# A change to a kernel

A Trainium2 kernel in raw Bass. Each change is traced through the code before it is run; then its result is given, and at the end why.

## The inputs

The reference program's inputs, by name, type and shape:

~~~text
x: float32 [16, 256, 256]
ctx_1024: float32 [16, 256, 256]
L0_xattn_Wi: float32 [256, 256]
L0_xattn_bi: float32 [256]
L0_xattn_Wg: float32 [256, 256]
L0_xattn_bg: float32 [256]
L0_xattn_A: float32 [256, 256]
L0_xattn_Bm: float32 [256, 256]
L0_xattn_Wo: float32 [256, 256]
L0_xattn_bo: float32 [256]
L0_xattn_decay: float32 [1, 16, 1]
L0_ffn_w_gate: float32 [1024, 256]
L0_ffn_w_up: float32 [1024, 256]
L0_ffn_w_down: float32 [256, 1024]
~~~

## The kernel

This version passes the check below. Parts that the changes do not touch are left out, as marked.

~~~python
from contextlib import ExitStack
import concourse.bass as bass
from concourse import mybir
F32 = mybir.dt.float32
BF16 = mybir.dt.bfloat16
ALU = mybir.AluOpType
ACT = mybir.ActivationFunctionType
AX = mybir.AxisListType
P = 128
BATCH, SEQ, DIM, INNER = 16, 256, 256, 1024
STEPS = P // BATCH
TILES = SEQ // STEPS
KB = DIM // P
JB = INNER // P
HALF = INNER // 2
LAST = STEPS - 1
LN_EPS = 1e-5
CLIP = 1e-5
QMAX = 127.0
MAGIC = 12582912.0
FIRST_PHASE, FIRST_STEADY, FIRST_DRAINING, END_PHASE = -3, 5, TILES - 3, TILES + 3
def gated_recurrence_ffn(nc, x, ctx_t, wi, bi, wg, bg, a, bm, wo, bo, decay, w_gate, w_up, w_down, out):
    with ExitStack() as stack:
        def sb(name, shape, dt=F32):
            return stack.enter_context(nc.sbuf_tensor(name, shape, dt))
        def pair(name, shape, dt=F32):
            return [sb(f"{name}{n}", shape, dt) for n in range(2)]
        def bank(name, dt=F32):
            return stack.enter_context(nc.psum_tensor(name, [P, 2048 // (4 if dt == F32 else 2)], dt))
        def sem(name):
            return stack.enter_context(nc.semaphore(name))
        def sems(name, n):
            return [sem(f"{name}{k}") for k in range(n)]
        wi_sb, wg_sb, a_sb, bm_sb, wo_sb = (sb(n, [P, KB, DIM]) for n in ("wi_sb", "wg_sb", "a_sb", "bm_sb", "wo_sb"))
        bi_sb, bg_sb, decay_sb = (sb(n, [P, KB]) for n in ("bi_sb", "bg_sb", "decay_sb"))
        bo_sb = sb("bo_sb", [P, DIM])
        w_f32 = [sb(f"w_f32_{m}", [P, 2 * INNER]) for m in range(3)]
        w_q = [sb(f"w_q_{m}", [P, 2 * INNER], BF16) for m in range(3)]
        wgate_q, wup_q = (w_q[m][:, :].rearrange("p (k n) -> p k n", k=KB) for m in range(2))
        wdown_q = w_q[2][:, :].rearrange("p (j n) -> p j n", j=JB)
        abs_junk = sb("abs_junk", [P, 2 * INNER])
        w_abs_sum, w_mean, w_scale = (sb(n, [P, 3]) for n in ("w_abs_sum", "w_mean", "w_scale"))
        ident = sb("ident", [P, P])
        ident_bf = sb("ident_bf", [P, P], BF16)
        ones = sb("ones", [P, P])
# ... lines 46 to 50 left out
        r_run = sb("r_run", [P, KB, BATCH, STEPS + 1])
        stats1, mv1, var1, rstd1 = sb("stats1", [P, 6]), sb("mv1", [P, 2]), sb("var1", [P, 1]), sb("rstd1", [P, 1])
        xn = pair("xn", [P, DIM])
        ret = sb("ret", [P, KB, STEPS, BATCH])
        inp = sb("inp", [P, KB, P])
        gate = pair("gate", [P, KB, STEPS, BATCH])
        cand = pair("cand", [P, KB, STEPS, BATCH])
        kept = sb("kept", [P, KB, BATCH])
        blend = sb("blend", [P, KB, BATCH])
        state = pair("state", [P, KB, STEPS, BATCH])
        x_res = pair("x_res", [P, DIM])
        x2 = pair("x2", [P, DIM])
        stats2, mv2, var2, rstd2 = sb("stats2", [P, 6]), sb("mv2", [P, 2]), sb("var2", [P, 1]), sb("rstd2", [P, 1])
# ... lines 64 to 67 left out
        gu_step = pair("gu_step", [P, 2])
        sig = sb("sig", [P, INNER])
        h = sb("h", [P, INNER])
        h_max, h_clip, h_inv, h_scale, = (sb(n, [P, 1]) for n in ("h_max", "h_clip", "h_inv", "h_scale"))
        d_step = pair("d_step", [P, 1])
        h_round = sb("h_round", [P, INNER])
        hq = sb("hq", [P, INNER], BF16)
        hq_t = sb("hq_t", [P, JB, P], BF16)
        x_out = pair("x_out", [P, DIM])
        z_bank = [bank(f"z_bank{n}") for n in range(2)]
        front, back = bank("front"), bank("back")
        g_bank, u_bank = [bank(f"g_bank{n}") for n in range(2)], [bank(f"u_bank{n}") for n in range(2)]
        z = [zb[:, 0:DIM].rearrange("p (k t b) -> p k t b", k=KB, b=BATCH) for zb in z_bank]
        xn_t = front[:, 0:DIM].rearrange("p (k t b) -> p k t b", k=KB, b=BATCH)
        inp_ps = front[:, DIM:2 * DIM].rearrange("p (k n) -> p k n", k=KB)
        gate_ps = front[:, 0:DIM].rearrange("p (k n) -> p k n", k=KB)
        h_t = front[:, :].bitcast(BF16).rearrange("p (j n) -> p j n", j=JB)
        wo_ps = back[:, 0:DIM]
        y_t = back[:, DIM:2 * DIM].rearrange("p (k n) -> p k n", k=KB)
        down_ps = back[:, 0:DIM]
        attn_w = sems("attn_w", 5)
        small_w = sem("small_w")
        ffn_w = sems("ffn_w", 3)
        x_loaded, ctx_loaded, res_loaded, stored = (sems(n, 2) for n in ("x_loaded", "ctx_loaded", "res_loaded", "stored"))
        pool_const, ident_zero, ident_done, mask_zero, mask_done, state_zero = (
            sem(n) for n in ("pool_const", "ident_zero", "ident_done", "mask_zero", "mask_done", "state_zero"))
        w_summed, w_totalled, w_meaned, w_scaled, w_rounded, w_clamped, w_ready = (
            sem(n) for n in ("w_summed", "w_totalled", "w_meaned", "w_scaled", "w_rounded", "w_clamped", "w_ready"))
        squared, carried, scanned = sem("squared"), sem("carried"), sem("scanned")
        stats1_done, mv1_done, var1_done, rstd1_done, xn_done = (
            sem(n) for n in ("stats1_done", "mv1_done", "var1_done", "rstd1_done", "xn_done"))
        xn_t_done, ret_done, wi_done, inp_done, wg_done, gate_done, cand_done, bm_done = (
            sem(n) for n in ("xn_t_done", "ret_done", "wi_done", "inp_done", "wg_done", "gate_done", "cand_done", "bm_done"))
        kept_done, blend_done, z_done, state_done = (
            sems(n, STEPS) for n in ("kept_done", "blend_done", "z_done", "state_done"))
        bo_added, wo_done, x2_done, stats2_done, mv2_done, var2_done, rstd2_done = (
            sem(n) for n in ("bo_added", "wo_done", "x2_done", "stats2_done", "mv2_done", "var2_done", "rstd2_done"))
        y_done, y_max_done, y_step_done, y_scale_done, gu_step_done, y_round_done, y_t_done, yq_t_done = (
            sem(n) for n in ("y_done", "y_max_done", "y_step_done", "y_scale_done", "gu_step_done", "y_round_done",
                             "y_t_done", "yq_t_done"))
        gu_done, sig_done, silu_done, h_done = (sems(n, 2) for n in ("gu_done", "sig_done", "silu_done", "h_done"))
        h_max_done, h_clip_done, h_inv_done, h_scale_done, d_step_done, h_round_done, hq_done = (
            sem(n) for n in ("h_max_done", "h_clip_done", "h_inv_done", "h_scale_done", "d_step_done", "h_round_done",
                             "hq_done"))
        h_t_done, hq_t_done, down_done, out_done = (sem(n) for n in ("h_t_done", "hq_t_done", "down_done", "out_done"))
        def active(tile):
            base, off = tile
            return not isinstance(base, int) or 0 <= base + off < TILES
        def after(eng, semaphore, tile, back_by=0):
            base, off = tile
            count = base + (off + 1 - back_by)
            if not isinstance(count, int) or count > 0:
                eng.wait_ge(semaphore, count)
# ... lines 121 to 126 left out
        def phases(eng, phase):
            for p in range(FIRST_PHASE, FIRST_STEADY):
                phase(0, p)
            with eng.Fori(FIRST_STEADY + 1, FIRST_DRAINING, 2) as i:
                phase(i, -1)
                phase(i, 0)
            for p in range(FIRST_DRAINING, END_PHASE):
                phase(0, p)
# ... lines 135 to 145 left out
            def phase(base, off):
                early, now, stored_tile = (base, off + 3), (base, off), (base, off - 3)
                if active(early):
                    load_front(early)
                if active(now):
                    after(sp, x2_done, now, 2)
                    sp.dma_start(x_res[off % 2][:, :], x[base + off, :, :]).then_inc(res_loaded[off % 2], 16)
                if active(stored_tile):
                    after(sp, out_done, stored_tile)
                    sp.dma_start(out[base + (off - 3), :, :], x_out[(off - 3) % 2][:, :]).then_inc(
                        stored[(off - 3) % 2], 16)
# ... lines 157 to 201 left out
        def _(act):
# ... lines 203 to 213 left out
            def cast_weights():
                for m in range(3):
                    act.wait_ge(w_clamped, m + 1)
                    nc.scalar.activation(w_q[m][:, :], w_f32[m][:, :], ACT.Copy, bias=-MAGIC).then_inc(w_ready, 1)
            def inp_half(tile, k):
                nc.scalar.activation(inp[:, k, :], inp_ps[:, k, :], ACT.Identity, bias=bi_sb[:, k:k + 1])
            def phase(base, off):
                b = off % 2
                front_tile, now, back_tile, h_tile = (base, off + 1), (base, off), (base, off - 1), (base, off - 2)
                if isinstance(base, int) and off == -1:
                    sum_weights()
                if isinstance(base, int) and off == 0:
                    cast_weights()
                for s in range(STEPS):
                    if active(now):
                        if s == 0:
                            after(act, wo_done, now, 2)
                        after(act, z_done[s], now)
                        nc.scalar.activation(state[b][:, :, s, :], z[b][:, :, s, :],
                                             ACT.Tanh).then_inc(state_done[s], 1)
                    if s == 0 and active(h_tile):
                        after(act, gu_done[1], h_tile)
                        after(act, silu_done[1], h_tile, 1)
                        nc.scalar.activation(sig[:, HALF:], g_bank[1][:, :], ACT.Sigmoid,
                                             scale=gu_step[b][:, 0:1]).then_inc(sig_done[1], 1)
                    if s == 2 and active(front_tile):
                        after(act, wi_done, front_tile)
                        after(act, cand_done, front_tile, 1)
                        after(act, bm_done, front_tile, 1)
                        nc.scalar.activation(inp[:, 0, :], inp_ps[:, 0, :], ACT.Identity, bias=bi_sb[:, 0:1])
                        nc.scalar.activation(inp[:, 1, :], inp_ps[:, 1, :], ACT.Identity,
                                             bias=bi_sb[:, 1:2]).then_inc(inp_done, 1)
                    if s == 3 and active(front_tile):
                        after(act, wg_done, front_tile)
                        after(act, kept_done[LAST], front_tile, 2)
                        g = gate[1 - b][:, :, :, :].rearrange("p k t b -> p k (t b)")
                        nc.scalar.activation(g[:, 0, :], gate_ps[:, 0, :], ACT.Sigmoid, bias=bg_sb[:, 0:1])
                        nc.scalar.activation(g[:, 1, :], gate_ps[:, 1, :], ACT.Sigmoid,
                                             bias=bg_sb[:, 1:2]).then_inc(gate_done, 1)
                    if s == 4 and active(back_tile):
                        after(act, y_t_done, back_tile)
                        after(act, gu_done[1], back_tile, 1)
                        nc.scalar.activation(yq_t[:, :, :], y_t[:, :, :], ACT.Copy, bias=-MAGIC).then_inc(yq_t_done, 1)
                    if s == 4 and active(h_tile):
                        after(act, h_scale_done, h_tile)
                        after(act, hq_done, h_tile, 1)
                        nc.scalar.activation(h_round[:, :], h[:, :], ACT.Copy, bias=MAGIC,
                                             scale=h_scale[:, 0:1]).then_inc(h_round_done, 1)
                    if s == 6 and active(back_tile):
                        after(act, gu_done[0], back_tile)
                        after(act, gu_step_done, back_tile)
                        after(act, silu_done[0], back_tile, 1)
                        nc.scalar.activation(sig[:, 0:HALF], g_bank[0][:, :], ACT.Sigmoid,
                                             scale=gu_step[1 - b][:, 0:1]).then_inc(sig_done[0], 1)
                    if s == 7 and active(h_tile):
                        after(act, h_t_done, h_tile)
                        after(act, down_done, h_tile, 1)
                        nc.scalar.copy(hq_t[:, :, :], h_t[:, :, :]).then_inc(hq_t_done, 1)
            act.wait_ge(small_w, 64)
            phases(act, phase)
        @block.vector
        def _(dve):
# ... lines 276 to 285 left out
                                            decay_sb[:, k:k + 1], None, ALU.mult).then_inc(mask_done, 1)
                dve.wait_ge(mask_done, KB)
                dve.wait_ge(state_zero, 2)
            def quantise_weights():
                dve.wait_ge(w_totalled, 1)
                nc.vector.tensor_scalar(w_mean[:, :], front[:, 0:3], 1.0 / (DIM * INNER), CLIP, ALU.mult,
                                        ALU.max).then_inc(w_meaned, 1)
                dve.wait_ge(w_meaned, 1)
                nc.vector.reciprocal(w_scale[:, :], w_mean[:, :]).then_inc(w_scaled, 1)
                dve.wait_ge(w_scaled, 1)
                for m in range(3):
                    nc.vector.tensor_scalar(w_f32[m][:, :], w_f32[m][:, :], w_scale[:, m:m + 1], MAGIC, ALU.mult,
                                            ALU.add).then_inc(w_rounded, 1)
                for m in range(3):
                    dve.wait_ge(w_rounded, m + 1)
                    nc.vector.tensor_scalar(w_f32[m][:, :], w_f32[m][:, :], MAGIC - 1.0, MAGIC + 1.0, ALU.max,
                                            ALU.min).then_inc(w_clamped, 1)
            def recur(tile, s):
                base, off = tile
                b = off % 2
                if s == 0:
                    after(dve, cand_done, tile)
                    after(dve, gate_done, tile)
                    after(dve, state_done[LAST], tile, 1)
                    before = state[1 - b][:, :, LAST, :]
                else:
                    after(dve, state_done[s - 1], tile)
                    before = state[b][:, :, s - 1, :]
                nc.vector.tensor_tensor(kept[:, :, :], gate[b][:, :, s, :], before, ALU.mult).then_inc(kept_done[s], 1)
                after(dve, kept_done[s], tile)
                nc.vector.tensor_tensor(blend[:, :, :], kept[:, :, :], cand[b][:, :, s, :],
                                        ALU.add).then_inc(blend_done[s], 1)
            def silu_half(tile, n, step):
                after(dve, sig_done[n], tile)
                if n == 0:
                    after(dve, h_round_done, tile, 1)
                nc.vector.scalar_tensor_tensor(h[:, n * HALF:(n + 1) * HALF], g_bank[n][:, :], step[:, 0:1],
                                               sig[:, n * HALF:(n + 1) * HALF], ALU.mult,
                                               ALU.mult).then_inc(silu_done[n], 1)
            def up_half(tile, n):
                after(dve, silu_done[n], tile)
                nc.vector.tensor_tensor(h[:, n * HALF:(n + 1) * HALF], h[:, n * HALF:(n + 1) * HALF], u_bank[n][:, :],
                                        ALU.mult).then_inc(h_done[n], 1)
            def phase(base, off):
# ... lines 330 to 332 left out
                for s in range(STEPS):
# ... lines 334 to 339 left out
                        nc.vector.scalar_tensor_tensor(x_out[1 - b][:, :], down_ps, d_step[1 - b][:, :], x2[1 - b][:, :],
                                                       ALU.mult, ALU.add).then_inc(out_done, 1)
                    if s == 0 and active(h_tile):
                        up_half(h_tile, 0)
                    if s == 1 and active(front_tile):
                        after(dve, xn_t_done, front_tile)
                        after(dve, scanned, front_tile)
                        after(dve, wi_done, front_tile, 1)
                        nc.vector.tensor_tensor(ret[:, :, :, :], xn_t,
                                                r_run[:, :, :, 1:STEPS + 1].rearrange("p k b t -> p k t b"),
                                                ALU.mult).then_inc(ret_done, 1)
                    if s == 1 and active(h_tile):
                        silu_half(h_tile, 1, gu_step[b])
                    if s == 2 and active(back_tile):
                        after(dve, wo_done, back_tile)
                        after(dve, bo_added, back_tile)
                        after(dve, out_done, back_tile, 2)
                        nc.vector.tensor_tensor(x2[1 - b][:, :], wo_ps, x_res[1 - b][:, :], ALU.add).then_inc(x2_done, 1)
                        after(dve, x2_done, back_tile)
                        nc.vector.bn_stats(stats2[:, :], x2[1 - b][:, :]).then_inc(stats2_done, 1)
                        after(dve, stats2_done, back_tile)
                    if s == 2 and active(h_tile):
                        up_half(h_tile, 1)
                    if s == 2 and active(back_tile):
                        nc.vector.bn_aggr(mv2[:, :], stats2[:, :]).then_inc(mv2_done, 1)
                    if s == 3 and active(h_tile):
                        after(dve, h_done[0], h_tile)
                        after(dve, h_done[1], h_tile)
                        nc.vector.tensor_reduce(h_max[:, :], h[:, :], AX.X, ALU.max,
# ... lines 369 to 377 left out
                        after(dve, h_round_done, h_tile, 1)
                        nc.vector.tensor_scalar(h_scale[:, :], h_inv[:, :], QMAX, gu_step[b][:, 1:2], ALU.mult,
                                                ALU.mult).then_inc(h_scale_done, 1)
                    if s == 4 and active(back_tile):
                        after(dve, rstd2_done, back_tile)
                        nc.vector.tensor_scalar(y[:, :], x2[1 - b][:, :], mv2[:, 0:1], rstd2[:, :], ALU.subtract,
                                                ALU.mult).then_inc(y_done, 1)
# ... lines 385 to 395 left out
                        after(dve, y_t_done, back_tile, 1)
                        nc.vector.tensor_scalar(y_round[:, :], y[:, :], y_scale[:, :], MAGIC, ALU.mult,
                                                ALU.add).then_inc(y_round_done, 1)
                    if s == 5 and active(front_tile):
                        after(dve, gate_done, front_tile)
                        after(dve, inp_done, front_tile)
                        after(dve, blend_done[LAST], front_tile, 2)
                        nc.vector.scalar_tensor_tensor(
                            cand[1 - b][:, :, :, :].rearrange("p k t b -> p (k t b)"),
                            gate[1 - b][:, :, :, :].rearrange("p k t b -> p (k t b)"), 1.0,
                            inp[:, :, :].rearrange("p k n -> p (k n)"), ALU.subtract, ALU.mult,
                            reverse0=True).then_inc(cand_done, 1)
                    if s == 5 and active(h_tile):
                        after(dve, h_round_done, h_tile)
                        after(dve, h_t_done, h_tile, 1)
                        nc.vector.tensor_scalar(hq[:, :], h_round[:, :], -MAGIC, None, ALU.add).then_inc(hq_done, 1)
                    if s == 6 and active(norm_tile):
                        after_dma(dve, x_loaded, norm_tile)
                        nc.vector.bn_stats(stats1[:, :], x_in[b][:, :]).then_inc(stats1_done, 1)
                        if isinstance(base, int) and off == -2:
# ... lines 416 to 426 left out
                            decay_mask[:, :, :, :].rearrange("p k b t -> p (k b t)"),
                            scan_in[:, :, :, :].rearrange("p k b t -> p (k b t)"), 0.0, ALU.mult,
                            ALU.add).then_inc(scanned, 1)
                    if s == 7 and active(norm_tile):
                        after(dve, rstd1_done, norm_tile)
                        after(dve, xn_t_done, norm_tile, 2)
                        nc.vector.tensor_scalar(xn[b][:, :], x_in[b][:, :], mv1[:, 0:1], rstd1[:, :], ALU.subtract,
                                                ALU.mult).then_inc(xn_done, 1)
                    if s == 7 and active(back_tile):
                        silu_half(back_tile, 0, gu_step[1 - b])
                if isinstance(base, int) and off == -1:
                    quantise_weights()
            phases(dve, phase)
        @block.tensor
        def _(pe):
            def product(out_ps, weights, moving, done):
                for n in range(KB):
                    for k in range(KB):
                        last = nc.tensor.matmul(out_ps[:, n, :], weights[:, k, n * P:(n + 1) * P], moving[:, k, :],
                                                start=(k == 0), stop=(k == KB - 1))
                last.then_inc(done, 1)
            def gate_up(tile, n):
                for weights, ps in ((wgate_q, g_bank[n]), (wup_q, u_bank[n])):
                    for k in range(KB):
                        last = nc.tensor.matmul(ps[:, :], yq_t[:, k, :], weights[:, k, n * HALF:(n + 1) * HALF],
                                                start=(k == 0), stop=(k == KB - 1))
                last.then_inc(gu_done[n], 1)
            def phase(base, off):
                b = off % 2
                static = isinstance(base, int)
                now, front_tile = (base, off), (base, off + 1)
                back_tile, h_tile, last_tile = (base, off - 1), (base, off - 2), (base, off - 3)
                for s in range(STEPS):
                    if active(now):
                        after(pe, blend_done[s], now)
                        for n in range(KB):
                            for k in range(KB):
                                last = nc.tensor.matmul(z[b][:, n, s, :], a_sb[:, k, n * P:(n + 1) * P], blend[:, k, :],
                                                        start=False, stop=True, skip_group_check=True)
                        last.then_inc(z_done[s], 1)
                    if s == 0 and active(front_tile):
                        after(pe, xn_done, front_tile)
                        after(pe, hq_t_done, last_tile)
                        for k in range(KB):
                            last = nc.tensor.transpose(front[:, k * P:(k + 1) * P], xn[1 - b][:, k * P:(k + 1) * P],
                                                       ident[:, :])
                        last.then_inc(xn_t_done, 1)
                    if s == 1 and active(back_tile):
                        if static and off == 1:
                            pe.wait_ge(attn_w[4], 16)
# ... lines 477 to 481 left out
                                                    stop=(k == KB - 1))
                        last.then_inc(wo_done, 1)
                    if s == 2 and active(front_tile):
                        after(pe, ret_done, front_tile)
                        product(inp_ps, wi_sb, ret[:, :, :, :].rearrange("p k t b -> p k (t b)"), wi_done)
                    if s == 3 and active(front_tile):
                        after(pe, inp_done, front_tile)
                        product(gate_ps, wg_sb, inp, wg_done)
                    if s == 4 and active(back_tile):
                        after(pe, y_round_done, back_tile)
                        for k in range(KB):
                            last = nc.tensor.transpose(y_t[:, k, :], y_round[:, k * P:(k + 1) * P], ident[:, :])
                        last.then_inc(y_t_done, 1)
                    if s == 4 and active(front_tile):
                        after(pe, state_done[LAST], front_tile, 2)
                        for n in range(KB):
                            for k in range(KB):
                                last = nc.tensor.matmul(z_bank[1 - b][:, n * P:(n + 1) * P],
                                                        bm_sb[:, k, n * P:(n + 1) * P], inp[:, k, :],
                                                        start=(n == 0 and k == 0), stop=True, skip_group_check=True)
                        last.then_inc(bm_done, 1)
                    if s == 5 and active(back_tile):
                        if static and off == 1:
                            pe.wait_ge(w_ready, 3)
                        after(pe, yq_t_done, back_tile)
                        after(pe, h_done[0], back_tile, 1)
                        gate_up(back_tile, 0)
                    if s == 6 and active(h_tile):
                        after(pe, hq_done, h_tile)
                        after(pe, gate_done, front_tile if active(front_tile) else (0, TILES - 1))
                        for j in range(JB):
                            last = nc.tensor.transpose(h_t[:, j, :], hq[:, j * P:(j + 1) * P], ident_bf[:, :])
                        last.then_inc(h_t_done, 1)
                    if s == 6 and active(back_tile):
                        after(pe, h_done[1], back_tile, 1)
                        gate_up(back_tile, 1)
# ... lines 518 to 523 left out
                        last.then_inc(down_done, 1)
                if static and off == -1:
                    pe.wait_ge(w_summed, 3)
                    pe.wait_ge(gate_done, 1)
                    nc.tensor.matmul(front[:, 0:3], ones[:, :], w_abs_sum[:, :], start=True,
                                     stop=True).then_inc(w_totalled, 1)
                if static and off == 0:
                    pass
            pe.wait_ge(ident_done, 1)
            for n in range(4):
                pe.wait_ge(attn_w[n], 16)
            phases(pe, phase)
_INS = ["x", "ctx_t", "wi", "bi", "wg", "bg", "a", "bm", "wo", "bo", "decay", "w_gate", "w_up", "w_down"]
def kernel(x, ctx_1024, L0_xattn_Wi, L0_xattn_bi, L0_xattn_Wg, L0_xattn_bg, L0_xattn_A, L0_xattn_Bm, L0_xattn_Wo,
# ... lines 538 to 542 left out
    def by_feature(v):
        return np.ascontiguousarray(np.asarray(v).reshape(KB, P).T)
# ... lines 545 to 561 left out
    args = [nc.dram_tensor(n, arrays[n].shape, _mybir.dt.from_np(arrays[n].dtype), kind="ExternalInput").ap()
            for n in _INS]
    args.append(nc.dram_tensor("out", (TILES, P, DIM), _mybir.dt.float32, kind="ExternalOutput").ap())
# ... lines 565 to 568 left out
~~~

## The check

Each version is built for the chip and then run in the instruction-level simulator with its race detector on. The run must end, and the outputs must be finite and agree with the reference within bounds. A version can fail by a data race, a semaphore race, a deadlock, NaN or inf, wrong values, a read of memory that it has not written, or a refusal by the build. The simulator fills memory that was never written with NaN and refuses most reads of bytes that still belong to an earlier tile. The race detector takes semaphore waits and drains, with what follows from them, as order. Queue order serves between TensorE's matmuls and transposes, except in the row-tile case below; on another engine it does not order a compute instruction's write after an earlier compute instruction's read, whatever the distance. It also counts as data races, when nothing orders them, two engines on one PSUM bank and 32-partition quadrant, reads included; two matmuls from different row tiles of one tiling mode into one bank and quadrant; and two Pool instructions in which different Q7 cores both read or both write the same 16 partitions, the cores being counted from each operand's start partition. A wait on an engine's compute instruction covers its earlier compute instructions. Most reads of SBUF or PSUM bytes last written under another tensor's name are refused, padding included.

## Change 1, to the kernel above

~~~diff
--- before.py
+++ after.py
@@ -3,6 +3,7 @@
 from concourse import mybir
 F32 = mybir.dt.float32
 BF16 = mybir.dt.bfloat16
+F16 = mybir.dt.float16
 ALU = mybir.AluOpType
 ACT = mybir.ActivationFunctionType
 AX = mybir.AxisListType
@@ -17,6 +18,8 @@
 LN_EPS = 1e-5
 CLIP = 1e-5
 QMAX = 127.0
+KEPT_UNIT = 4096.0
+A_PARTS = 3
 MAGIC = 12582912.0
 FIRST_PHASE, FIRST_STEADY, FIRST_DRAINING, END_PHASE = -3, 5, TILES - 3, TILES + 3
 def gated_recurrence_ffn(nc, x, ctx_t, wi, bi, wg, bg, a, bm, wo, bo, decay, w_gate, w_up, w_down, out):
@@ -34,6 +37,8 @@
         wi_sb, wg_sb, a_sb, bm_sb, wo_sb = (sb(n, [P, KB, DIM]) for n in ("wi_sb", "wg_sb", "a_sb", "bm_sb", "wo_sb"))
         bi_sb, bg_sb, decay_sb = (sb(n, [P, KB]) for n in ("bi_sb", "bg_sb", "decay_sb"))
         bo_sb = sb("bo_sb", [P, DIM])
+        a_part = [sb(f"a_part{n}", [P, KB, DIM], BF16) for n in range(A_PARTS)]
+        a_rest = [sb(f"a_rest{n}", [P, KB, DIM]) for n in range(A_PARTS)]
         w_f32 = [sb(f"w_f32_{m}", [P, 2 * INNER]) for m in range(3)]
         w_q = [sb(f"w_q_{m}", [P, 2 * INNER], BF16) for m in range(3)]
         wgate_q, wup_q = (w_q[m][:, :].rearrange("p (k n) -> p k n", k=KB) for m in range(2))
@@ -54,9 +59,9 @@
         ret = sb("ret", [P, KB, STEPS, BATCH])
         inp = sb("inp", [P, KB, P])
         gate = pair("gate", [P, KB, STEPS, BATCH])
-        cand = pair("cand", [P, KB, STEPS, BATCH])
+        cand = sb("cand", [P, KB, P])
         kept = sb("kept", [P, KB, BATCH])
-        blend = sb("blend", [P, KB, BATCH])
+        kept_hi, kept_lo = sb("kept_hi", [P, KB, BATCH], F16), sb("kept_lo", [P, KB, BATCH], F16)
         state = pair("state", [P, KB, STEPS, BATCH])
         x_res = pair("x_res", [P, DIM])
         x2 = pair("x2", [P, DIM])
@@ -91,15 +96,16 @@
         x_loaded, ctx_loaded, res_loaded, stored = (sems(n, 2) for n in ("x_loaded", "ctx_loaded", "res_loaded", "stored"))
         pool_const, ident_zero, ident_done, mask_zero, mask_done, state_zero = (
             sem(n) for n in ("pool_const", "ident_zero", "ident_done", "mask_zero", "mask_done", "state_zero"))
+        a_scaled, a_part_done, a_rest_done = sem("a_scaled"), sem("a_part_done"), sem("a_rest_done")
         w_summed, w_totalled, w_meaned, w_scaled, w_rounded, w_clamped, w_ready = (
             sem(n) for n in ("w_summed", "w_totalled", "w_meaned", "w_scaled", "w_rounded", "w_clamped", "w_ready"))
         squared, carried, scanned = sem("squared"), sem("carried"), sem("scanned")
         stats1_done, mv1_done, var1_done, rstd1_done, xn_done = (
             sem(n) for n in ("stats1_done", "mv1_done", "var1_done", "rstd1_done", "xn_done"))
-        xn_t_done, ret_done, wi_done, inp_done, wg_done, gate_done, cand_done, bm_done = (
-            sem(n) for n in ("xn_t_done", "ret_done", "wi_done", "inp_done", "wg_done", "gate_done", "cand_done", "bm_done"))
-        kept_done, blend_done, z_done, state_done = (
-            sems(n, STEPS) for n in ("kept_done", "blend_done", "z_done", "state_done"))
+        xn_t_done, ret_done, wi_done, inp_done, wg_done, gate_done, cand_done, bm_done, ac_done = (
+            sem(n) for n in ("xn_t_done", "ret_done", "wi_done", "inp_done", "wg_done", "gate_done", "cand_done", "bm_done", "ac_done"))
+        hi_done, kept_done, lo_done, z_done, state_done = (
+            sems(n, STEPS) for n in ("hi_done", "kept_done", "lo_done", "z_done", "state_done"))
         bo_added, wo_done, x2_done, stats2_done, mv2_done, var2_done, rstd2_done = (
             sem(n) for n in ("bo_added", "wo_done", "x2_done", "stats2_done", "mv2_done", "var2_done", "rstd2_done"))
         y_done, y_max_done, y_step_done, y_scale_done, gu_step_done, y_round_done, y_t_done, yq_t_done = (
@@ -215,8 +221,6 @@
                 for m in range(3):
                     act.wait_ge(w_clamped, m + 1)
                     nc.scalar.activation(w_q[m][:, :], w_f32[m][:, :], ACT.Copy, bias=-MAGIC).then_inc(w_ready, 1)
-            def inp_half(tile, k):
-                nc.scalar.activation(inp[:, k, :], inp_ps[:, k, :], ACT.Identity, bias=bi_sb[:, k:k + 1])
             def phase(base, off):
                 b = off % 2
                 front_tile, now, back_tile, h_tile = (base, off + 1), (base, off), (base, off - 1), (base, off - 2)
@@ -231,18 +235,18 @@
                         after(act, z_done[s], now)
                         nc.scalar.activation(state[b][:, :, s, :], z[b][:, :, s, :],
                                              ACT.Tanh).then_inc(state_done[s], 1)
-                    if s == 0 and active(h_tile):
-                        after(act, gu_done[1], h_tile)
-                        after(act, silu_done[1], h_tile, 1)
-                        nc.scalar.activation(sig[:, HALF:], g_bank[1][:, :], ACT.Sigmoid,
-                                             scale=gu_step[b][:, 0:1]).then_inc(sig_done[1], 1)
-                    if s == 2 and active(front_tile):
+                    if s == 1 and active(front_tile):
                         after(act, wi_done, front_tile)
                         after(act, cand_done, front_tile, 1)
                         after(act, bm_done, front_tile, 1)
                         nc.scalar.activation(inp[:, 0, :], inp_ps[:, 0, :], ACT.Identity, bias=bi_sb[:, 0:1])
                         nc.scalar.activation(inp[:, 1, :], inp_ps[:, 1, :], ACT.Identity,
                                              bias=bi_sb[:, 1:2]).then_inc(inp_done, 1)
+                    if s == 2 and active(h_tile):
+                        after(act, h_scale_done, h_tile)
+                        after(act, hq_done, h_tile, 1)
+                        nc.scalar.activation(h_round[:, :], h[:, :], ACT.Copy, bias=MAGIC,
+                                             scale=h_scale[:, 0:1]).then_inc(h_round_done, 1)
                     if s == 3 and active(front_tile):
                         after(act, wg_done, front_tile)
                         after(act, kept_done[LAST], front_tile, 2)
@@ -254,21 +258,17 @@
                         after(act, y_t_done, back_tile)
                         after(act, gu_done[1], back_tile, 1)
                         nc.scalar.activation(yq_t[:, :, :], y_t[:, :, :], ACT.Copy, bias=-MAGIC).then_inc(yq_t_done, 1)
-                    if s == 4 and active(h_tile):
-                        after(act, h_scale_done, h_tile)
-                        after(act, hq_done, h_tile, 1)
-                        nc.scalar.activation(h_round[:, :], h[:, :], ACT.Copy, bias=MAGIC,
-                                             scale=h_scale[:, 0:1]).then_inc(h_round_done, 1)
-                    if s == 6 and active(back_tile):
-                        after(act, gu_done[0], back_tile)
-                        after(act, gu_step_done, back_tile)
-                        after(act, silu_done[0], back_tile, 1)
-                        nc.scalar.activation(sig[:, 0:HALF], g_bank[0][:, :], ACT.Sigmoid,
-                                             scale=gu_step[1 - b][:, 0:1]).then_inc(sig_done[0], 1)
-                    if s == 7 and active(h_tile):
+                    if s == 5 and active(h_tile):
                         after(act, h_t_done, h_tile)
                         after(act, down_done, h_tile, 1)
                         nc.scalar.copy(hq_t[:, :, :], h_t[:, :, :]).then_inc(hq_t_done, 1)
+                    if s >= 6 and active(back_tile):
+                        n = s - 6
+                        after(act, gu_done[n], back_tile)
+                        after(act, gu_step_done, back_tile)
+                        after(act, silu_done[n], back_tile, 1)
+                        nc.scalar.activation(sig[:, n * HALF:(n + 1) * HALF], g_bank[n][:, :], ACT.Sigmoid,
+                                             scale=gu_step[1 - b][:, 0:1]).then_inc(sig_done[n], 1)
             act.wait_ge(small_w, 64)
             phases(act, phase)
         @block.vector
@@ -286,6 +286,18 @@
                                             decay_sb[:, k:k + 1], None, ALU.mult).then_inc(mask_done, 1)
                 dve.wait_ge(mask_done, KB)
                 dve.wait_ge(state_zero, 2)
+            def split_a():
+                dve.wait_ge(attn_w[3], 16)
+                nc.vector.tensor_scalar(a_rest[0][:, :, :], a_sb[:, :, :], 1.0 / KEPT_UNIT, None,
+                                        ALU.mult).then_inc(a_scaled, 1)
+                dve.wait_ge(a_scaled, 1)
+                for n in range(A_PARTS):
+                    if n:
+                        dve.wait_ge(a_part_done, n)
+                        nc.vector.tensor_tensor(a_rest[n][:, :, :], a_rest[n - 1][:, :, :], a_part[n - 1][:, :, :],
+                                                ALU.subtract).then_inc(a_rest_done, 1)
+                        dve.wait_ge(a_rest_done, n)
+                    nc.vector.tensor_copy(a_part[n][:, :, :], a_rest[n][:, :, :]).then_inc(a_part_done, 1)
             def quantise_weights():
                 dve.wait_ge(w_totalled, 1)
                 nc.vector.tensor_scalar(w_mean[:, :], front[:, 0:3], 1.0 / (DIM * INNER), CLIP, ALU.mult,
@@ -304,17 +316,19 @@
                 base, off = tile
                 b = off % 2
                 if s == 0:
-                    after(dve, cand_done, tile)
                     after(dve, gate_done, tile)
                     after(dve, state_done[LAST], tile, 1)
                     before = state[1 - b][:, :, LAST, :]
                 else:
                     after(dve, state_done[s - 1], tile)
                     before = state[b][:, :, s - 1, :]
-                nc.vector.tensor_tensor(kept[:, :, :], gate[b][:, :, s, :], before, ALU.mult).then_inc(kept_done[s], 1)
+                nc.vector.scalar_tensor_tensor(kept_hi[:, :, :], before, KEPT_UNIT, gate[b][:, :, s, :], ALU.mult,
+                                               ALU.mult).then_inc(hi_done[s], 1)
+                nc.vector.scalar_tensor_tensor(kept[:, :, :], before, KEPT_UNIT, gate[b][:, :, s, :], ALU.mult,
+                                               ALU.mult).then_inc(kept_done[s], 1)
                 after(dve, kept_done[s], tile)
-                nc.vector.tensor_tensor(blend[:, :, :], kept[:, :, :], cand[b][:, :, s, :],
-                                        ALU.add).then_inc(blend_done[s], 1)
+                nc.vector.tensor_tensor(kept_lo[:, :, :], kept[:, :, :], kept_hi[:, :, :],
+                                        ALU.subtract).then_inc(lo_done[s], 1)
             def silu_half(tile, n, step):
                 after(dve, sig_done[n], tile)
                 if n == 0:
@@ -340,29 +354,9 @@
                         nc.vector.scalar_tensor_tensor(x_out[1 - b][:, :], down_ps, d_step[1 - b][:, :], x2[1 - b][:, :],
                                                        ALU.mult, ALU.add).then_inc(out_done, 1)
                     if s == 0 and active(h_tile):
-                        up_half(h_tile, 0)
-                    if s == 1 and active(front_tile):
-                        after(dve, xn_t_done, front_tile)
-                        after(dve, scanned, front_tile)
-                        after(dve, wi_done, front_tile, 1)
-                        nc.vector.tensor_tensor(ret[:, :, :, :], xn_t,
-                                                r_run[:, :, :, 1:STEPS + 1].rearrange("p k b t -> p k t b"),
-                                                ALU.mult).then_inc(ret_done, 1)
+                        silu_half(h_tile, 1, gu_step[b])
+                        up_half(h_tile, 1)
                     if s == 1 and active(h_tile):
-                        silu_half(h_tile, 1, gu_step[b])
-                    if s == 2 and active(back_tile):
-                        after(dve, wo_done, back_tile)
-                        after(dve, bo_added, back_tile)
-                        after(dve, out_done, back_tile, 2)
-                        nc.vector.tensor_tensor(x2[1 - b][:, :], wo_ps, x_res[1 - b][:, :], ALU.add).then_inc(x2_done, 1)
-                        after(dve, x2_done, back_tile)
-                        nc.vector.bn_stats(stats2[:, :], x2[1 - b][:, :]).then_inc(stats2_done, 1)
-                        after(dve, stats2_done, back_tile)
-                    if s == 2 and active(h_tile):
-                        up_half(h_tile, 1)
-                    if s == 2 and active(back_tile):
-                        nc.vector.bn_aggr(mv2[:, :], stats2[:, :]).then_inc(mv2_done, 1)
-                    if s == 3 and active(h_tile):
                         after(dve, h_done[0], h_tile)
                         after(dve, h_done[1], h_tile)
                         nc.vector.tensor_reduce(h_max[:, :], h[:, :], AX.X, ALU.max,
@@ -378,7 +372,21 @@
                         after(dve, h_round_done, h_tile, 1)
                         nc.vector.tensor_scalar(h_scale[:, :], h_inv[:, :], QMAX, gu_step[b][:, 1:2], ALU.mult,
                                                 ALU.mult).then_inc(h_scale_done, 1)
-                    if s == 4 and active(back_tile):
+                    if s == 2 and active(back_tile):
+                        after(dve, wo_done, back_tile)
+                        after(dve, bo_added, back_tile)
+                        after(dve, out_done, back_tile, 2)
+                        nc.vector.tensor_tensor(x2[1 - b][:, :], wo_ps, x_res[1 - b][:, :], ALU.add).then_inc(x2_done, 1)
+                        after(dve, x2_done, back_tile)
+                        nc.vector.bn_stats(stats2[:, :], x2[1 - b][:, :]).then_inc(stats2_done, 1)
+                        after(dve, stats2_done, back_tile)
+                    if s == 2 and active(h_tile):
+                        after(dve, h_round_done, h_tile)
+                        after(dve, h_t_done, h_tile, 1)
+                        nc.vector.tensor_scalar(hq[:, :], h_round[:, :], -MAGIC, None, ALU.add).then_inc(hq_done, 1)
+                    if s == 2 and active(back_tile):
+                        nc.vector.bn_aggr(mv2[:, :], stats2[:, :]).then_inc(mv2_done, 1)
+                    if s == 3 and active(back_tile):
                         after(dve, rstd2_done, back_tile)
                         nc.vector.tensor_scalar(y[:, :], x2[1 - b][:, :], mv2[:, 0:1], rstd2[:, :], ALU.subtract,
                                                 ALU.mult).then_inc(y_done, 1)
@@ -396,20 +404,16 @@
                         after(dve, y_t_done, back_tile, 1)
                         nc.vector.tensor_scalar(y_round[:, :], y[:, :], y_scale[:, :], MAGIC, ALU.mult,
                                                 ALU.add).then_inc(y_round_done, 1)
-                    if s == 5 and active(front_tile):
+                    if s == 4 and active(front_tile):
                         after(dve, gate_done, front_tile)
                         after(dve, inp_done, front_tile)
-                        after(dve, blend_done[LAST], front_tile, 2)
+                        after(dve, ac_done, front_tile, 1)
                         nc.vector.scalar_tensor_tensor(
-                            cand[1 - b][:, :, :, :].rearrange("p k t b -> p (k t b)"),
+                            cand[:, :, :].rearrange("p k n -> p (k n)"),
                             gate[1 - b][:, :, :, :].rearrange("p k t b -> p (k t b)"), 1.0,
                             inp[:, :, :].rearrange("p k n -> p (k n)"), ALU.subtract, ALU.mult,
                             reverse0=True).then_inc(cand_done, 1)
-                    if s == 5 and active(h_tile):
-                        after(dve, h_round_done, h_tile)
-                        after(dve, h_t_done, h_tile, 1)
-                        nc.vector.tensor_scalar(hq[:, :], h_round[:, :], -MAGIC, None, ALU.add).then_inc(hq_done, 1)
-                    if s == 6 and active(norm_tile):
+                    if s == 4 and active(norm_tile):
                         after_dma(dve, x_loaded, norm_tile)
                         nc.vector.bn_stats(stats1[:, :], x_in[b][:, :]).then_inc(stats1_done, 1)
                         if isinstance(base, int) and off == -2:
@@ -427,13 +431,23 @@
                             decay_mask[:, :, :, :].rearrange("p k b t -> p (k b t)"),
                             scan_in[:, :, :, :].rearrange("p k b t -> p (k b t)"), 0.0, ALU.mult,
                             ALU.add).then_inc(scanned, 1)
-                    if s == 7 and active(norm_tile):
+                    if s == 5 and active(norm_tile):
                         after(dve, rstd1_done, norm_tile)
                         after(dve, xn_t_done, norm_tile, 2)
                         nc.vector.tensor_scalar(xn[b][:, :], x_in[b][:, :], mv1[:, 0:1], rstd1[:, :], ALU.subtract,
                                                 ALU.mult).then_inc(xn_done, 1)
+                    if s == 7 and active(norm_tile):
+                        after(dve, xn_t_done, norm_tile)
+                        after(dve, scanned, norm_tile)
+                        after(dve, wi_done, norm_tile, 1)
+                        nc.vector.tensor_tensor(ret[:, :, :, :], xn_t,
+                                                r_run[:, :, :, 1:STEPS + 1].rearrange("p k b t -> p k t b"),
+                                                ALU.mult).then_inc(ret_done, 1)
                     if s == 7 and active(back_tile):
                         silu_half(back_tile, 0, gu_step[1 - b])
+                        up_half(back_tile, 0)
+                if isinstance(base, int) and off == -2:
+                    split_a()
                 if isinstance(base, int) and off == -1:
                     quantise_weights()
             phases(dve, phase)
@@ -445,6 +459,18 @@
                         last = nc.tensor.matmul(out_ps[:, n, :], weights[:, k, n * P:(n + 1) * P], moving[:, k, :],
                                                 start=(k == 0), stop=(k == KB - 1))
                 last.then_inc(done, 1)
+            def into_z(b, n, weights, moving, start=False):
+                for k in range(KB):
+                    last = nc.tensor.matmul(z_bank[b][:, n * P:(n + 1) * P], weights[:, k, n * P:(n + 1) * P],
+                                            moving[:, k, :], start=(start and k == 0), stop=True, skip_group_check=True)
+                return last
+            def step_products(tile, s, kept_part, parts):
+                for part in range(parts):
+                    for n in range(KB):
+                        for k in range(KB):
+                            last = nc.tensor.matmul(z[tile[1] % 2][:, n, s, :], a_part[part][:, k, n * P:(n + 1) * P],
+                                                    kept_part[:, k, :], start=False, stop=True, skip_group_check=True)
+                return last
             def gate_up(tile, n):
                 for weights, ps in ((wgate_q, g_bank[n]), (wup_q, u_bank[n])):
                     for k in range(KB):
@@ -454,23 +480,21 @@
             def phase(base, off):
                 b = off % 2
                 static = isinstance(base, int)
-                now, front_tile = (base, off), (base, off + 1)
+                now, front_tile, norm_tile = (base, off), (base, off + 1), (base, off + 2)
                 back_tile, h_tile, last_tile = (base, off - 1), (base, off - 2), (base, off - 3)
                 for s in range(STEPS):
                     if active(now):
-                        after(pe, blend_done[s], now)
-                        for n in range(KB):
-                            for k in range(KB):
-                                last = nc.tensor.matmul(z[b][:, n, s, :], a_sb[:, k, n * P:(n + 1) * P], blend[:, k, :],
-                                                        start=False, stop=True, skip_group_check=True)
-                        last.then_inc(z_done[s], 1)
+                        if static and off == 0 and s == 0:
+                            pe.wait_ge(a_part_done, A_PARTS)
+                        after(pe, hi_done[s], now)
+                        step_products(now, s, kept_hi, A_PARTS)
+                        after(pe, lo_done[s], now)
+                        step_products(now, s, kept_lo, A_PARTS - 1).then_inc(z_done[s], 1)
                     if s == 0 and active(front_tile):
-                        after(pe, xn_done, front_tile)
-                        after(pe, hq_t_done, last_tile)
-                        for k in range(KB):
-                            last = nc.tensor.transpose(front[:, k * P:(k + 1) * P], xn[1 - b][:, k * P:(k + 1) * P],
-                                                       ident[:, :])
-                        last.then_inc(xn_t_done, 1)
+                        if static and off == -1:
+                            pe.wait_ge(attn_w[0], 16)
+                        after(pe, ret_done, front_tile)
+                        product(inp_ps, wi_sb, ret[:, :, :, :].rearrange("p k t b -> p k (t b)"), wi_done)
                     if s == 1 and active(back_tile):
                         if static and off == 1:
                             pe.wait_ge(attn_w[4], 16)
@@ -482,36 +506,49 @@
                                                     stop=(k == KB - 1))
                         last.then_inc(wo_done, 1)
                     if s == 2 and active(front_tile):
-                        after(pe, ret_done, front_tile)
-                        product(inp_ps, wi_sb, ret[:, :, :, :].rearrange("p k t b -> p k (t b)"), wi_done)
-                    if s == 3 and active(front_tile):
+                        if static and off == -1:
+                            pe.wait_ge(attn_w[1], 16)
                         after(pe, inp_done, front_tile)
                         product(gate_ps, wg_sb, inp, wg_done)
+                    if s == 3 and active(front_tile):
+                        if static and off == -1:
+                            pe.wait_ge(attn_w[2], 16)
+                        after(pe, state_done[LAST], front_tile, 2)
+                        for n in range(KB):
+                            last = into_z(1 - b, n, bm_sb, inp, start=(n == 0))
+                        last.then_inc(bm_done, 1)
+                    if s == 4 and active(h_tile):
+                        after(pe, hq_done, h_tile)
+                        after(pe, gate_done, front_tile if active(front_tile) else (0, TILES - 1))
+                        for j in range(JB):
+                            last = nc.tensor.transpose(h_t[:, j, :], hq[:, j * P:(j + 1) * P], ident_bf[:, :])
+                        last.then_inc(h_t_done, 1)
                     if s == 4 and active(back_tile):
                         after(pe, y_round_done, back_tile)
                         for k in range(KB):
                             last = nc.tensor.transpose(y_t[:, k, :], y_round[:, k * P:(k + 1) * P], ident[:, :])
                         last.then_inc(y_t_done, 1)
                     if s == 4 and active(front_tile):
-                        after(pe, state_done[LAST], front_tile, 2)
-                        for n in range(KB):
-                            for k in range(KB):
-                                last = nc.tensor.matmul(z_bank[1 - b][:, n * P:(n + 1) * P],
-                                                        bm_sb[:, k, n * P:(n + 1) * P], inp[:, k, :],
-                                                        start=(n == 0 and k == 0), stop=True, skip_group_check=True)
-                        last.then_inc(bm_done, 1)
+                        if static and off == -1:
+                            pe.wait_ge(attn_w[3], 16)
+                        after(pe, cand_done, front_tile)
+                        into_z(1 - b, 0, a_sb, cand)
                     if s == 5 and active(back_tile):
                         if static and off == 1:
                             pe.wait_ge(w_ready, 3)
                         after(pe, yq_t_done, back_tile)
                         after(pe, h_done[0], back_tile, 1)
                         gate_up(back_tile, 0)
-                    if s == 6 and active(h_tile):
-                        after(pe, hq_done, h_tile)
-                        after(pe, gate_done, front_tile if active(front_tile) else (0, TILES - 1))
-                        for j in range(JB):
-                            last = nc.tensor.transpose(h_t[:, j, :], hq[:, j * P:(j + 1) * P], ident_bf[:, :])
-                        last.then_inc(h_t_done, 1)
+                    if s == 5 and active(front_tile):
+                        into_z(1 - b, 1, a_sb, cand).then_inc(ac_done, 1)
+                    if s == 6 and active(norm_tile):
+                        after(pe, xn_done, norm_tile)
+                        after(pe, hq_t_done, h_tile)
+                        after(pe, gate_done, front_tile)
+                        for k in range(KB):
+                            last = nc.tensor.transpose(front[:, k * P:(k + 1) * P], xn[b][:, k * P:(k + 1) * P],
+                                                       ident[:, :])
+                        last.then_inc(xn_t_done, 1)
                     if s == 6 and active(back_tile):
                         after(pe, h_done[1], back_tile, 1)
                         gate_up(back_tile, 1)
@@ -527,11 +564,7 @@
                     pe.wait_ge(gate_done, 1)
                     nc.tensor.matmul(front[:, 0:3], ones[:, :], w_abs_sum[:, :], start=True,
                                      stop=True).then_inc(w_totalled, 1)
-                if static and off == 0:
-                    pass
             pe.wait_ge(ident_done, 1)
-            for n in range(4):
-                pe.wait_ge(attn_w[n], 16)
             phases(pe, phase)
 _INS = ["x", "ctx_t", "wi", "bi", "wg", "bg", "a", "bm", "wo", "bo", "decay", "w_gate", "w_up", "w_down"]
 def kernel(x, ctx_1024, L0_xattn_Wi, L0_xattn_bi, L0_xattn_Wg, L0_xattn_bg, L0_xattn_A, L0_xattn_Bm, L0_xattn_Wo,
~~~

### Trace

**1. Hunks in order.**
- Constants: `F16`, `KEPT_UNIT`, `A_PARTS`.
- SBUF: adds `a_part` (3 x [128,2,256] bf16) and `a_rest` (3 x fp32). `cand` becomes single. `blend` gives way to `kept_hi` and `kept_lo` in fp16.
- Semaphores: adds `a_scaled`, `a_part_done`, `a_rest_done`, `ac_done`, `hi_done`, `lo_done`; `blend_done` goes.
- ACT: `inp` moves to s=1, `h_round` to s=2, `hq_t` to s=5. Both `sig` halves sit at s=6 and 7 for `back_tile`.
- DVE: adds `split_a` at the end of phase -2. `recur` writes hi, kept and lo. The silu/up halves, `h_max` chain, `hq`, `y`, `cand`, `stats1` and `xn` move earlier. `ret` moves from s=1 (`front_tile`) to s=7 (`norm_tile`).
- PE: adds `into_z` and `step_products`. The `wi` product moves to s=0, `wg` to s=2, `bm` to s=3, `h_t` to s=4. The xn transpose into `front` moves from s=0 (`front_tile`) to s=6 (`norm_tile`). The up-front `attn_w` waits are spread out.

**2. Space and operands.** `a_part` adds 3 KiB per partition, `a_rest` 6 KiB, and `cand` gives back 2 KiB. Growth is small. `kept_hi` is bounded by 4096 because |tanh| and the gate do not exceed 1, so fp16 holds it. Matmul operands bf16 x fp16 are both 2-byte, writing fp32 PSUM. `kept_lo` reads SBUF on DVE, which is legal. No refusal is visible.

**3. `split_a`.** `a_rest[0]` is written after `attn_w[3]`, and `a_scaled` is waited before the first copy. For n=1, `a_part_done` 1 precedes the subtract and `a_rest_done` 1 the copy; n=2 uses 2 and 2. PE waits `a_part_done` 3 before tile 0's first step. Each name is written before it is read.

**4. Recurrence buffers.** Could `kept_hi` be overwritten while PE reads it? At s=1 DVE waits `state_done[0]`, which follows `z_done[0]`, attached to the last `kept_lo` matmul. That covers the hi matmuls, and also DVE's own earlier read of `kept`, since PE waited `lo_done[0]`. At s=0 of tile 1 the wait is `state_done[LAST]` at 1. For tile 0 it has count 0, and `before` is the zeroed state. `after(dve, kept_done[s], tile)` covers the earlier hi write before lo reads it. Closed.

**5. z banks.** Tile t's `bm` starts with `start=(n == 0)` and k=0, which clears the bank's bits. By the Trainium skill's PSUM page, the n=1 columns then overwrite once and accumulate afterwards. The a·cand products and the steps add with `start=False`. The `bm` overwrite waits `state_done[LAST]` for the tile two back. ACT's read after `z_done[s]` covers the earlier PE writes, and step s+1 waits a hi that follows `state_done[s]`. No collision there.

**6. `cand`, `inp`, `gate`.** `cand` is rewritten after `ac_done` of the previous tile, incremented at PE s=5. `inp` is rewritten after the previous `cand_done` and `bm_done`; `bm` follows `wg` on PE. `gate` is rewritten after `kept_done[LAST]` two tiles back, and kept is the last gate reader in `recur`. All three close.

**7. FFN reordering.** `h` half 0 is rewritten after `h_round_done` of the previous tile. `gate_up` waits `h_done[n]` of the previous tile, past both ACT's and DVE's bank reads. `hq` waits the previous `h_t_done`, and `hq_t` the previous `down_done`. A cycle? In a steady phase `wi` (PE 0) feeds `inp` (ACT 1), `wg` (PE 2), gate (ACT 3), cand (DVE 4) and a·cand (PE 4 and 5). `h_scale` (DVE 1) feeds `h_round` (ACT 2), `hq` (DVE 2), `h_t` (PE 4) and `hq_t` (ACT 5). Each wait points backward in s or to an earlier block of the same s, so no cycle appears in the printed lines.

**8. Bank `front`, steady phase.** PE s=0 writes `inp_ps` after `ret_done`; s=2 writes `gate_ps` after `inp_done`; s=4 writes `h_t` after `gate_done`; s=6 transposes after `hq_t_done` and `gate_done`. DVE s=7 reads `xn_t`, and the next phase's s=0 waits `ret_done`. Steady trips hold.

**9. Bank `front`, phase -1.** Here base is the integer 0 and off is -1, so the front tile is 0 and the norm tile is 1. At s=6 PE waits `xn_done` 2 and `gate_done` 1, then transposes tile 1 into `front[:, 0:256]`, raising `xn_t_done` to 2. DVE at s=7 waits `xn_t_done` 2, `scanned` 2 and `wi_done` 1, then reads all of `xn_t` into `ret`.

After its s loop PE reaches the block that was kept: `pe.wait_ge(w_summed, 3)`, `pe.wait_ge(gate_done, 1)`, then `nc.tensor.matmul(front[:, 0:3], ones...)`. Does anything make that write follow DVE's `ret` read? `gate_done` 1 was already met before the transpose. In phase -1 the back and h tiles are -2 and -3, so `gate_up` and `h_t` are inactive. No `ret_done` 2 wait stands before the write; that comes at phase 0, s=0.

**10. Could `w_summed` supply the order?** The body of `sum_weights` is left out, so its increments are unseen. ACT calls it at the start of phase -1, before tile 0's `inp` and gate. Tile 1's `ret` needs `xn_t_done` 2, whose transpose needs `gate_done` 1, which ACT issues after `sum_weights`. If those sums waited on `ret` 2, the chain would be circular. So `w_summed` cannot carry that order.

Previously this worked because `front` was idle after tile 0's gate: tile 1's transpose came only in phase 0. Now the three columns overlap live `xn_t` data, and the PE write and the DVE read share one bank and every quadrant. The PSUM page warns that such a pair is not arbitrated. Queue order even lets the matmul run right behind the transpose.

**11. The matching read.** `quantise_weights` reads `front[:, 0:3]` at the end of phase -1, and phase 0's `wi` product writes the same bank. That product follows tile 0's first step on PE, which waits `hi_done[0]`. DVE issues that after `quantise_weights`, and the wait covers earlier DVE instructions. This pair closes.

**12. Forecast.** One fault remains: the total matmul of phase -1 writes `front[:, 0:3]` with no order against DVE's read of tile 1's `xn_t`. It is present on every schedule. Corrupted `ret` values for three columns would be a later symptom. A data race is expected first.

Verdict before the run: it fails with a data race (chance of passing: 4 in 100).

### Result

The version failed with a data race.

~~~text
PsumBankConflict: PSUM bank conflict (core 0): DVE READ(front) and the earlier PE WRITE(front) both use PSUM bank 2, partitions 0-31, and nothing orders them: the earlier instruction is PE instruction #21 and engine DVE is only synchronized with PE instructions through #20.
Prior Instruction I-2006 :  PE Matmult wait:S[gate_done]>=1 out=[dt.float32@front_set:[[512, 128], [1, 3]]] in=[dt.float32@w_abs_sum_set:[[3, 128], [1, 3]], dt.float32@ones_set:[[128, 128], [1, 128]]] start_tensor_calc=True stop_tensor_calc=True tile_size=(128, 128) tile_position=(0, 0)  update:S[w_totalled]++1
Current Instruction I-878 : DVE TensorTensor wait:S[wi_done]>=1 out=[dt.float32@ret_set:[[256, 128], [1, 256]]] in=[dt.float32@front_set:[[512, 128], [1, 256]], dt.float32@r_run_set+1:[[288, 128], [144, 2], [1, 8], [9, 16]]] op=AluOpType.mult  update:S[ret_done]++1
~~~

## Trying a fix

Steps 9 and 10 found this fault: I-2006, PE #21, is the `front[:, 0:3]` total, and I-878 is tile 1's `ret` read, with DVE synchronized only through PE #20. The matmul must wait for `ret_done` 2, which also implies `gate_done` 1.

~~~diff
--- before.py
+++ after.py
@@ -562,5 +562,5 @@
                 if static and off == -1:
                     pe.wait_ge(w_summed, 3)
-                    pe.wait_ge(gate_done, 1)
+                    pe.wait_ge(ret_done, 2)
                     nc.tensor.matmul(front[:, 0:3], ones[:, :], w_abs_sum[:, :], start=True,
                                      stop=True).then_inc(w_totalled, 1)
~~~

Tile 1's `ret` is DVE's second and precedes `quantise_weights`, so the wait can be met and the total lands after `xn_t` is read. Phase 0's `wi` product follows `quantise_weights` through `hi_done[0]`. The third `ret_done` increment needs a later PE transpose, so the count is safe. Remaining risks are likely in left-out waits, or in accuracy of the split products. Chance of passing: 85 in 100.

The patched version passed the check.

The run confirms the order: the total lands after tile 1's `ret` read; it was not run on a chip. The patch cures the fault and keeps the change. The try's "must wait for `ret_done` 2" is too strong, since `back`, first written in phase 1 on the printed lines, was another place. The try's claim that `hi_done[0]` follows `quantise_weights` rests on the call of `recur`, which is in left-out lines. The risks that the try named, in left-out waits and in the accuracy of the split products, did not show.

## Why change 1 failed

The deciding rule comes from the PSUM page and the check: accesses by two engines to one bank and quadrant must be ordered, reads included. Before the change, tile 1's transpose came in phase 0, so `front` held no live data after tile 0's gate and `gate_done` was the right guard. A chip could go wrong too: the page gives a collision error or wrong data, and an early overwrite corrupts `ret`.

The trace in hindsight. The forecast was right. Step 9 decided it by asking what places the kept matmul after the `ret` read. Step 10's circularity excludes `w_summed` if its increments are in `sum_weights`, whose body is left out; the message bears out that nothing gave the order.

Step 12's "It is present on every schedule" holds for the missing order, which is the fault it names; only the overlap or overwrite depends on timing. Step 2 is false in "`cand` gives back 2 KiB": each `cand` tile holds 256 fp32 values, 1 KiB per partition, so going from two to one gives back 1 KiB. Step 1 is loose in saying that the silu halves move earlier: half 0's `silu_half(back_tile, 0, gu_step[1 - b])` stays at s=7. Neither slip touches the verdict.

The patched version settles the doubts of steps 3 to 8 for the simulator only. It keeps step 11's read of `front[:, 0:3]`, and that pair held. Step 7's no-cycle claim rested on the printed lines alone.

To carry over. When a pipeline stage is moved a phase earlier, recheck one-off setup code that borrows its PSUM bank: a wait that once proved the bank idle may now be met before the moved stage fills it.
